# A change to a kernel

A Trainium2 kernel in raw Bass. Each change is traced through the code before it is run; then its result is given, and at the end why.

## The inputs

From the reference program:

~~~python
kernel_name = 'mk_xattn_ffn_d2_seqx_r4_6e1f30'
~~~

The reference program's inputs, by name, type and shape:

~~~text
x: float32 [16, 128, 256]
ctx_1024: float32 [16, 128, 256]
L0_xattn_igate_kernel: float32 [768, 8]
L0_xattn_igate_bias: float32 [8]
L0_xattn_fgate_kernel: float32 [768, 8]
L0_xattn_fgate_bias: float32 [8]
L0_ffn_gate_w: float32 [256, 8]
L0_ffn_gate_b: float32 [8]
L0_ffn_w1: float32 [8, 256, 1024]
L0_ffn_b1: float32 [8, 1024]
L0_ffn_w2: float32 [8, 1024, 256]
L0_ffn_b2: float32 [8, 256]
L1_xattn_Wq: float32 [256, 256]
L1_xattn_bq: float32 [256]
L1_xattn_Wv: float32 [256, 256]
L1_xattn_bv: float32 [256]
L1_ffn_qweights: int32 [6, 256, 256]
L1_ffn_scales: float32 [6, 256, 16]
L1_ffn_biases: float32 [6, 256]
L1_ffn_lora_a: float32 [6, 32, 256]
L1_ffn_lora_b: float32 [6, 256, 32]
L1_ffn_ln_gamma: float32 [3, 256]
L1_ffn_ln_beta: float32 [3, 256]
~~~

## The kernel

This version passes the check below. Parts that the changes do not touch are left out, as marked.

~~~python
from contextlib import ExitStack
import concourse.bass as bass
from concourse import mybir
P = 128
ALU = mybir.AluOpType
ACT = mybir.ActivationFunctionType
AX = mybir.AxisListType
F32 = mybir.dt.float32
F32R = mybir.dt.float32r
BF16 = mybir.dt.bfloat16
I32 = mybir.dt.int32
U32 = mybir.dt.uint32
# ... lines 13 to 17 left out
def mega_kernel(nc, x, ctx, igate_kernel, igate_bias, fgate_kernel, fgate_bias, gate_w, gate_b,
                w1, b1, w2, b2, Wq, bq, Wv, bv, qweights, scales, biases, lora_a, lora_b,
                ln_gamma, ln_beta, out):
    NB, S, D = x.shape
    NH = igate_kernel.shape[1]
    HD = D // NH
    E, _, FF = w1.shape
    NL, _, _ = qweights.shape
    NBLK = NL // 2
    R = lora_a.shape[1]
    T = NB * S
    DC, FC = D // P, FF // P
    CAP = int(CAP_FACTOR * T / E)
    SLOTS = E * CAP
    G = 4
    NG = NB // G
    GT = G * P
    HU = NH // 2
    HA = HD + 1
    MT = -(-CAP // P)
    MTAIL = CAP - (MT - 1) * P
    NS = D // GROUP
    assert S == P and NH * NB == P and DC == 2 and HU * HD == P and SLOTS % P == 0
    with ExitStack() as stack:
        def sb(name, shape, dt=F32):
            return stack.enter_context(nc.sbuf_tensor(name, shape, dt))
        def region(name, kilobytes):
            first = -(-nc.sbuf_base // 32) * 32
            sb(name, [P, kilobytes * 256])
            return first
        def place(name, first, shape, dt=F32):
            return nc.alloc_sbuf_tensor_at(name, shape, dt, offset=first)
        def sem(name):
            return stack.enter_context(nc.semaphore(name))
        slots_dram = nc.dram_tensor("slots_dram", (SLOTS, D), F32).ap()
        experts_dram = nc.dram_tensor("experts_dram", (SLOTS, D), F32).ap()
        xres = sb("xres", [P, NB, D])
# ... lines 55 to 65 stand in the diff
        gk_raw = sb("gk_raw", [P, 3 * DC, 2 * NH])
        gk_ctx = sb("gk_ctx", [P, DC, 2 * NH])
        gate_bias = sb("gate_bias", [2 * NH, 1])
        router_w = sb("router_w", [P, DC, E])
        router_b = sb("router_b", [P, E])
        wq_sb = sb("wq_sb", [P, DC, D])
        wv_sb = sb("wv_sb", [P, DC, D])
        bias_row = sb("bias_row", [P, NBLK, D])
# ... lines 74 to 76 left out
        lbT = place("lbT", mixed + 4 * KB, [R, 2, D])
        B1, GA, BE, BI, BQ, BV = 0, E * FC, E * FC + NBLK * DC, E * FC + 2 * NBLK * DC, \
            E * FC + (2 * NBLK + NL) * DC, E * FC + (2 * NBLK + NL) * DC + DC
        NROWS = BV + DC
        rows = sb("rows", [NROWS, P])
        cols = sb("cols", [P, NROWS])
# ... lines 83 to 104 left out
        gates_sb = place("gates_sb", mixed, [2 * NH, 2, GT])
# ... lines 106 to 110 left out
        neg_hi = place("neg_hi", mixed + 8 * KB, [P, NH, P], F32R)
        neg_lo = place("neg_lo", mixed + 12 * KB, [P, NH, P], F32R)
        scratch = place("scratch", weights, [P, 8 * GT])
        def view(buf, at, *shape):
            n = 1
            for s in shape:
                n *= s
            flat = buf[:, at:at + n]
            if len(shape) == 1:
                return flat
            names = "abcd"[:len(shape)]
            return flat.rearrange(f"p ({' '.join(names)}) -> p {' '.join(names)}",
                                  **dict(zip(names, shape)))
        decay = view(scratch, 0, 2, HU, P)
        cmat = view(scratch, 2 * GT, 2, HU, P)
        qblk = view(scratch, 4 * GT, 4, HU, P)
        xn = view(scratch, 6 * GT, 4, D)
        xn2 = place("xn2", mixed, [P, 8, D])
        work = place("work", weights + 16 * KB, [P, 8 * D])
        v_aug = sb("v_aug", [P, 2, NH, HA])
        sq = view(work, 0, NH, HD)
        yh = view(work, D, NH, HD)
        xn2T = view(work, 2 * D, 2, DC, P)
        heads_out = view(work, 4 * D, 2, NH, HA)
        gsc = place("gsc", weights + 24 * KB, [P, 8, P])
        wraw = place("wraw", weights + 16 * KB, [P, 2, DC, D], I32)
        wdeq = view(work, 4 * D, 2, DC, D)
        small = sb("small", [P, 8, NH])
        lg = sb("lg", [P, 2, E])
# ... lines 140 to 152 left out
        xin = place("xin", features, [P, 2, MT, D])
        xT_hi = place("xT_hi", features + 6 * KB, [P, DC, CAP], F32R)
        xT_lo = place("xT_lo", features + 9 * KB, [P, DC, CAP], F32R)
        h_hi = place("h_hi", features + 12 * KB, [P, FC, CAP], F32R)
        h_lo = place("h_lo", features + 22 * KB, [P, FC, CAP], F32R)
        w1_raw = place("w1_raw", raw, [P, DC, FF])
        w2_raw = place("w2_raw", raw + 8 * KB, [P, FC, D])
        w1_hi = place("w1_hi", weights, [P, DC, FF], F32R)
        w1_lo = place("w1_lo", weights + 8 * KB, [P, DC, FF], F32R)
        w2_hi = place("w2_hi", weights + 16 * KB, [P, FC, D], F32R)
        w2_lo = place("w2_lo", weights + 24 * KB, [P, FC, D], F32R)
        y_sb = place("y_sb", mixed, [P, 2, MT, D])
        h_ring = place("h_ring", mixed + 8 * KB, [P, 4, CAP])
        H2 = FC // 2
# ... lines 167 to 175 stand in the diff
        xn4 = view(scratch, 4 * D, 2, D)
        smax = sb("smax", [P, 2, 2])
        inv_sum = sb("inv_sum", [P, 2])
        bst34 = sb("bst34", [P, 2, 6])
        bag34 = sb("bag34", [P, 2, 2, 2])
        veps34 = sb("veps34", [P, 2, 2])
        rstd34 = sb("rstd34", [P, 2, 2])
        b1_cur = sb("b1_cur", [P, 2, FC])
        affine = sb("affine", [P, 2, DC])
        yb = place("yb", weights, [P, 2 * G, D])
        zn = place("zn", weights + 8 * KB, [P, 2 * G, D])
        a_f = place("a_f", weights + 16 * KB, [P, 2, DC, GT])
        w2c_hi = place("w2c_hi", weights + 24 * KB, [P, DC, D], F32R)
        w2c_lo = place("w2c_lo", weights + 26 * KB, [P, DC, D], F32R)
        hg_hi = place("hg_hi", mixed, [P, 2, DC, GT], F32R)
        hg_lo = place("hg_lo", mixed + 8 * KB, [P, 2, DC, GT], F32R)
        a_hi = place("a_hi", raw, [P, 2, DC, GT], F32R)
        a_lo = place("a_lo", raw + 8 * KB, [P, 2, DC, GT], F32R)
# ... lines 194 to 198 left out
        o_sb = place("o_sb", weights + 28 * KB, [P, 4, D])
        bank = [stack.enter_context(nc.psum_tensor(f"bank{i}", [P, 512], F32)) for i in range(8)]
        x_in = [sem(f"x_in{g}") for g in range(NG)]
        ctx_in = [sem(f"ctx_in{g}") for g in range(NG)]
        gk_in, rows_in, router_in, attnw_in, ffnw_in, b2_in, biasrow_in = (
            sem(n) for n in ("gk_in", "rows_in", "router_in", "attnw_in", "ffnw_in", "b2_in", "biasrow_in"))
# ... lines 205 to 216 left out
        dve_consts, cols_turned, cols_ready = sem("dve_consts"), sem("cols_turned"), sem("cols_ready")
# ... lines 218 to 227 left out
            sem(n) for n in ("lb_turned", "lb_copied", "wdeq_ready", "wT_done", "wT_copied"))
        vT_done, vT_copied = sem("vT_done"), sem("vT_copied")
        qblk_ready, vaug_ready = [sem("qblk_even"), sem("qblk_odd")], sem("vaug_ready")
        maxb_done, qk_done, exp_done, qblk_zeroed, c_ready, cv_done, heads_copied = (
            sem(n) for n in ("maxb_done", "qk_done", "exp_done", "qblk_zeroed", "c_ready", "cv_done", "heads_copied"))
        sq_ready, ms_ready, rms_ready, yh_ready, var2_ready, rstd2_ready, xn2_ready = (
            sem(n) for n in ("sq_ready", "ms_ready", "rms_ready", "yh_ready", "var2_ready", "rstd2_ready", "xn2_ready"))
        xn2_turned, xn2T_copied, logits_done, logits_read, mask_ready, rank_done, rank_read, dest_ready = (
# ... lines 236 to 242 stand in the diff
        gath_zeroed, x2_ready, wtop_ready = sem("gath_zeroed"), sem("x2_ready"), sem("wtop_ready")
        var34_ready, rstd34_ready, xn3_ready, xn3_turned, xn3T_copied, q_done, q_copied = (
            sem(n) for n in ("var34_ready", "rstd34_ready", "xn3_ready", "xn3_turned", "xn3T_copied", "q_done", "q_copied"))
        score_done, smax_ready, attn_ready, attn_turned, attnT_copied, ctxv_done = (
            sem(n) for n in ("score_done", "smax_ready", "attn_ready", "attn_turned", "attnT_copied", "ctxv_done"))
        x3_ready, xn4_ready, xn4_turned, h_ready = (
            sem(n) for n in ("x3_ready", "xn4_ready", "xn4_turned", "h_ready"))
        wT_lo_ready, hg_hi_ready, hg_lo_ready, a_hi_ready, a_lo_ready, shift5_ready = (
            sem(n) for n in ("wT_lo_ready", "hg_hi_ready", "hg_lo_ready", "a_hi_ready", "a_lo_ready", "shift5_ready"))
        w2cur_ready, yf_done, yb_ready, var5_ready, rstd5_ready, zn_ready, zn_turned, a_ready, y2_done = (
            sem(n) for n in ("w2cur_ready", "yf_done", "yb_ready", "var5_ready", "rstd5_ready", "zn_ready",
                             "zn_turned", "a_ready", "y2_done"))
# ... lines 255 to 263 stand in the diff
            xv = x.rearrange("t p d -> p t d")
            cv = ctx.rearrange("t p d -> p t d")
            for g in range(NG):
                sp.dma_start(xres[:, g * G:(g + 1) * G, :], xv[:, g * G:(g + 1) * G, :]).then_inc(x_in[g], 16)
                sp.dma_start(ctx_tok[:, g * G:(g + 1) * G, :], cv[:, g * G:(g + 1) * G, :]).then_inc(ctx_in[g], 16)
            for at, src in ((B1, b1), (GA, ln_gamma), (BE, ln_beta), (BI, biases)):
                n = src.shape[0] * src.shape[1] // P
                sp.dma_start(rows[at:at + n, :], src.rearrange("n (c p) -> (n c) p", p=P)).then_inc(rows_in, 16)
            sp.dma_start(rows[BQ:BQ + DC, :], bq.rearrange("(c p) -> c p", p=P)).then_inc(rows_in, 16)
            sp.dma_start(rows[BV:BV + DC, :], bv.rearrange("(c p) -> c p", p=P)).then_inc(rows_in, 16)
# ... lines 274 to 283 left out
            sp.dma_start(router_w[:, :, :], gate_w.rearrange("(c p) e -> p c e", p=P)).then_inc(router_in, 16)
            sp.dma_start(router_b[:, :], gate_b.partition_broadcast(P)).then_inc(router_in, 16)
            sp.dma_start(wq_sb[:, :, :], Wq.rearrange("(c p) n -> p c n", p=P)).then_inc(attnw_in, 16)
            sp.dma_start(wv_sb[:, :, :], Wv.rearrange("(c p) n -> p c n", p=P)).then_inc(attnw_in, 16)
# ... lines 288 to 297 left out
            def load_slots(e, j):
                rows_e = slots_dram[bass.ds(e * CAP, CAP), :]
                sp.dma_start(xin[:, j, 0:MT - 1, :],
                             rows_e[0:(MT - 1) * P, :].rearrange("(m p) d -> p m d", p=P)).then_inc(xin_in[j], 16)
                sp.dma_start(xin[0:MTAIL, j, MT - 1, :], rows_e[(MT - 1) * P:CAP, :]).then_inc(xin_in[j], 16)
            def store_rows(e, j):
                rows_e = experts_dram[bass.ds(e * CAP, CAP), :]
                sp.wait_ge(y_ready, MT * e + MT)
                sp.dma_start(rows_e[0:(MT - 1) * P, :].rearrange("(m p) d -> p m d", p=P),
                             y_sb[:, j, 0:MT - 1, :]).then_inc(y_out[j], 16)
                sp.dma_start(rows_e[(MT - 1) * P:CAP, :], y_sb[0:MTAIL, j, MT - 1, :]).then_inc(y_out[j], 16)
# ... lines 309 to 340 left out
        def _(pool):
# ... lines 342 to 397 left out
            for i in range(LAST):
# ... lines 399 to 425 left out
            def split_h(q, g):
                for c in range(DC):
                    pool.wait_ge(hg_hi_ready, DC * q + (c + 1))
                    pool.tensor_tensor(hg_lo[:, g % 2, c, :], hT[:, c, g * GT:(g + 1) * GT],
# ... lines 430 to 458 left out
        def _(act):
# ... lines 460 to 463 left out
            def copy_ctx(t):
                act.wait_ge(ctx_turned, t + 1)
                nc.scalar.copy(ctxT[:, :, t * P:(t + 1) * P],
                               bank[2 + t % 2][:, 0:D].rearrange("p (c s) -> p c s", c=DC)).then_inc(ctx_copied, 1)
            def copy_xT(t):
                act.wait_ge(x_turned, t + 1)
                nc.scalar.copy(xnT[:, :, t * P:(t + 1) * P],
                               bank[t % 2][:, 0:D].rearrange("p (c s) -> p c s", c=DC)).then_inc(x_copied, 1)
            def copy_gates(g):
# ... lines 473 to 477 left out
                nc.scalar.activation(gates_sb[:, g % 2, :], bank[4 + g % 2][0:2 * NH, :],
                                     ACT.Identity, bias=gate_bias[:, 0:1]).then_inc(gates_copied, 1)
# ... lines 480 to 486 left out
            def lora(l):
# ... lines 488 to 490 left out
                nc.scalar.copy(lbT[:, l % 2, :], bank[2 + l % 2][0:R, 0:D]).then_inc(lb_copied, 1)
            def ffn_weight(l):
                act.wait_ge(wT_done, l + 1)
                nc.scalar.copy(wT_hi[:, l, :, :], bank[l % 2][:, :].rearrange("p (c n) -> p c n", c=DC)).then_inc(wT_copied, 1)
            def v_with_ones(b):
# ... lines 496 to 498 left out
                nc.scalar.copy(v_aug[:, b % 2, :, 0:HD],
                               ctx_tok[:, b, :].rearrange("p (h d) -> p h d", h=NH)).then_inc(vaug_ready, 1)
            def query_blocks(u):
# ... lines 502 to 504 left out
                elif u == 0:
# ... lines 506 to 515 left out
            nc.scalar.activation(gsc[:, 4, :], gsc[:, 3, :], ACT.Ln, bias=1.0).then_inc(fln_ready, 1)
# ... lines 517 to 526 left out
            def decays(u):
# ... lines 528 to 532 left out
                for h in range(HU):
                    col = (HU * (u % 2) + h) * NB + b
                    nc.scalar.activation(decay[:, u % 2, h, :], bank[u % 2][:, h * P:(h + 1) * P], ACT.Exp,
                                         bias=gT[:, col:col + 1]).then_inc(exp_done, 1)
            def heads_from_psum(b):
# ... lines 538 to 540 left out
                nc.scalar.copy(heads_out[:, b % 2, :, :],
                               bank[4 + b % 2][:, 0:NH * HA].rearrange("p (h d) -> p h d", h=NH)).then_inc(heads_copied, 1)
                act.wait_ge(heads_copied, b + 1)
                if b >= 1:
                    act.wait_ge(ms_ready, b)
                nc.scalar.activation(sq[:, :, :], heads_out[:, b % 2, :, 0:HD], ACT.Square,
                                     scale=float(HD) ** -0.5).then_inc(sq_ready, 1)
            def copy_xn2T(b):
                act.wait_ge(xn2_turned, b + 1)
# ... lines 550 to 561 stand in the diff
                    act.wait_ge(cv_done, 2 * NB)
                else:
# ... lines 564 to 572 stand in the diff
                if i < NB:
                    decays(2 * i)
                if i + 1 < NB:
                    query_blocks(2 * i + 2)
                if i < NB:
                    decays(2 * i + 1)
                if 4 <= i < NB + 4:
# ... lines 580 to 593 stand in the diff
                for c in range(DC):
                    act.wait_ge(xin_turned, DC * e + (c + 1))
                    nc.scalar.copy(xT_hi[:, c, :], bank[4 + c][:, 0:CAP]).then_inc(xT_hi_ready, 1)
            def w2_first(e, k):
                act.wait_ge(w2_in, 16 * e + 16)
                if k == 0:
                    if isinstance(e, int) and e == 0:
                        act.wait_ge(logits_done, NB)
                    else:
                        act.wait_ge(y_done, MT * e)
                half = slice(k * H2, (k + 1) * H2)
                nc.scalar.copy(w2_hi[:, half, :], w2_raw[:, half, :]).then_inc(w2_hi_ready, 1)
            def hidden(e, j):
                act.wait_ge(b1_ready, e + 1)
                for f in range(FC):
# ... lines 609 to 611 left out
                    nc.scalar.activation(h_ring[:, f % 4, :], bank[f % 4][:, 0:CAP], ACT.Relu,
                                         bias=b1_cur[:, j, f:f + 1]).then_inc(relu_ready, 1)
                    if f % 4 == 3:
                        act.wait_ge(relu_ready, FC * e + (f + 1))
                        nc.scalar.copy(h_hi[:, f, :], h_ring[:, f % 4, :]).then_inc(h_hi_act, 1)
# ... lines 617 to 627 left out
            with act.Fori(1, E // 2 - 1) as k:
                for j in range(2):
                    expert(2 * k + j, j)
            expert(E - 2, 0)
            expert(E - 1, 1, follows=False)
            def split_h(q, g, source):
                act.wait_ge(h_ready, source)
                if not isinstance(q, int) or q >= 2:
# ... lines 636 to 651 stand in the diff
                    if b >= 2:
                        act.wait_ge(attn_turned, b - 1)
# ... lines 654 to 667 stand in the diff
                    if b >= 2:
                        act.wait_ge(ctxv_done, b - 1)
                    nc.scalar.copy(attnT[:, b % 2, :], bank[2][:, 0:P]).then_inc(attnT_copied, 1)
                if TO_NORM <= i:
                    b = i - TO_NORM
                    act.wait_ge(xn4_turned, b + 1)
                    nc.scalar.copy(hT[:, :, b * P:(b + 1) * P],
# ... lines 675 to 680 stand in the diff
                    nc.scalar.activation(zn[:, (g % 2) * G + t, :], yb[:, (g % 2) * G + t, :], ACT.Identity,
                                         bias=shift5[:, g % 2, t:t + 1],
                                         scale=rstd5[:, g % 2, t:t + 1]).then_inc(zn_ready, 1)
            def gelu(n, g, c):
                act.wait_ge(zn_turned, DC * n + (c + 1))
                nc.scalar.activation(a_f[:, g % 2, c, :], bank[2 + c][:, :], ACT.Gelu,
                                     bias=affine[:, 1, c:c + 1],
                                     scale=affine[:, 0, c:c + 1]).then_inc(a_ready, 1)
            def round_a(n, g, c):
                act.wait_ge(a_ready, DC * n + (c + 1))
                nc.scalar.copy(a_hi[:, g % 2, c, :], a_f[:, g % 2, c, :]).then_inc(a_hi_ready, 1)
# ... lines 692 to 710 left out
        def _(dve):
# ... lines 712 to 756 left out
            vec.tensor_copy(cols[:, :], bank[6][:, 0:NROWS]).then_inc(cols_ready, 1)
# ... lines 758 to 868 left out
                need("bag2")
                vec.tensor_scalar(veps2[:, b % 2:b % 2 + 1], bag2[:, b % 2, 1:2], LN_EPS, None,
                                  ALU.add).then_inc(var2_ready, 1)
            def norm2(b):
                dve.wait_ge(rstd2_ready, b + 1)
                if b >= 8:
                    dve.wait_ge(scattered[b % 8], 32 * (b // 8))
                vec.tensor_scalar(xn2[:, b % 8, :], xres[:, b, :], bag2[:, b % 2, 0:1], rstd2[:, b % 2:b % 2 + 1],
# ... lines 877 to 883 stand in the diff
                for k in range(2):
                    mark("max", vec.max(top_v[:, 2 * j + k, :], lg[:, k, :]))
            def largest_at(j):
                need("max")
                for k in range(2):
                    mark("at", vec.max_index(top_i[:, 2 * j + k, :], top_v[:, 2 * j + k, :], lg[:, k, :]))
            def chosen_no(j):
                need("at")
# ... lines 892 to 901 left out
                                               pick[:, j % 2, :, 1, :], ALU.add))
            def seen_1(j):
                need("mask")
                vec.tensor_tensor(seen_bf[:, 2 * j + 1, :], seen_bf[:, 2 * j, :], mask_bf[:, j % 2, 0, :],
                                  ALU.add).then_inc(mask_ready, 1)
            def seen_2(j):
                dve.wait_ge(mask_ready, j + 1)
                step(vec.tensor_tensor(seen_bf[:, 2 * j + 2, :], seen_bf[:, 2 * j + 1, :], mask_bf[:, j % 2, 1, :],
# ... lines 910 to 916 stand in the diff
            def rank_2(j):
                dve.wait_ge(rank_read, j + 1)
                mark("rank", vec.tensor_reduce(rank[:, :, :], picked[:, :, :, :], AX.X, ALU.add))
            def slot_1(j):
                need("rank")
                two = slice(2 * j, 2 * j + 2)
                step(vec.tensor_scalar(over[:, :, :], rank[:, :, :], float(CAP), DROPPED, ALU.is_gt, ALU.mult))
                mark("slot", vec.scalar_tensor_tensor(out=base[:, :, :], in0=topi[:, two, :], scalar=float(CAP),
# ... lines 925 to 936 left out
            for i in range(LAST):
                one = 2 <= i < NB + 2
                two = 3 <= i < NB + 3
                route = i % 2 == 0 and 6 <= i < NB + 6
                place = i % 2 == 1 and 7 <= i < NB + 7
                jr, jp = (i - 6) // 2, (i - 7) // 2
                if 0 < 2 * i - 1 < 2 * NB:
                    weigh(2 * i - 1)
                if 4 <= i < NB + 4:
# ... lines 946 to 953 stand in the diff
                    largest(jr)
                if one:
                    den_1(i - 2)
                if two:
                    scale_heads(i - 3)
                if route:
                    largest_at(jr)
                if one:
# ... lines 962 to 967 left out
                    add_heads(i - 3)
                if route:
                    chosen_no(jr)
                if i < NB:
                    weigh(2 * i)
                if one:
                    mean_square(i - 2)
                if route:
# ... lines 976 to 981 stand in the diff
                    both_masks(jr)
                if place:
                    rank_2(jp)
                if two:
                    aggr2(i - 3)
                if route:
                    seen_1(jr)
                if place:
                    slot_1(jp)
# ... lines 991 to 994 left out
                if place:
                    slot_2(jp)
# ... lines 997 to 1006 left out
            def slots_lo(e, j):
                vec.tensor_copy(b1_cur[:, j, :], cols[:, bass.ds(B1 + FC * e, FC)]).then_inc(b1_ready, 1)
# ... lines 1009 to 1028 left out
            def result(e, j, m):
                n = P if m < MT - 1 else MTAIL
                dve.wait_ge(y_done, MT * e + (m + 1))
                bb = b2_row[0:n, bass.ds(e, 1), :].rearrange("p a d -> p (a d)")
                vec.tensor_tensor(y_sb[0:n, j, m, :], bank[6 + (MT * j + m) % 2][0:n, 0:D], bb, ALU.add).then_inc(y_ready, 1)
# ... lines 1034 to 1067 left out
            def score_max(b):
                dve.wait_ge(score_done, b + 1)
# ... lines 1070 to 1085 left out
            def norm3(b):
                dve.wait_ge(rstd34_ready, b + 1)
                if b >= 2:
                    dve.wait_ge(xn3_turned, b - 1)
# ... lines 1090 to 1131 left out
            PER_GROUP = 2 * G
# ... lines 1133 to 1142 left out
            def variance5(n, g):
                at = base_steps + PER_GROUP * n
                dve.wait_ge(dve_step, at + G)
# ... lines 1146 to 1148 left out
                dve.wait_ge(dve_step, at + 2 * G)
# ... lines 1150 to 1159 left out
            def update(blk, n, g):
                for o in range(DC):
                    dve.wait_ge(y2_done, DC * n + (o + 1))
                    h = hT[:, o, g * GT:(g + 1) * GT]
                    vec.scalar_tensor_tensor(out=h, in0=bank[4 + o][:, :],
                                             scalar=cols[:, bass.ds(BI + DC + 2 * DC * blk + o, 1)], in1=h,
# ... lines 1166 to 1173 left out
            def set_affine(blk):
                for k, at in ((0, GA), (1, BE)):
                    vec.tensor_copy(affine[:, k, :], cols[:, bass.ds(at + DC * blk, DC)]).then_inc(affine_ready, 1)
# ... lines 1177 to 1221 left out
        def _(pe):
            mm = pe.matmul
            def turn(dst, src, n=P):
                return pe.transpose(dst, src, ident[0:n, 0:n])
            pe.wait_ge(consts, 12)
            def turn_ctx(t):
# ... lines 1228 to 1230 left out
                for c in range(DC):
                    ins = turn(bank[2 + t % 2][:, c * P:(c + 1) * P], ctx_tok[:, t, c * P:(c + 1) * P])
                ins.then_inc(ctx_turned, 1)
            def turn_x(t):
# ... lines 1235 to 1237 left out
                for c in range(DC):
                    ins = turn(bank[t % 2][:, c * P:(c + 1) * P], xn[:, t % 4, c * P:(c + 1) * P])
                ins.then_inc(x_turned, 1)
            def gates(g, k):
# ... lines 1242 to 1248 left out
                at, c = slice(g * GT, (g + 1) * GT), k % DC
                kernel, acts = (gk_raw, xnT) if k < DC else (gk_ctx, ctxT)
                ins = mm(bank[4 + g % 2][0:2 * NH, :], kernel[:, c, :], acts[:, c, at], start=(k == 0), stop=(k == 2 * DC - 1))
                if k == 2 * DC - 1:
                    ins.then_inc(gates_done, 1)
            def turn_gates(g):
                pe.wait_ge(gates_copied, g + 1)
                for t in range(G):
                    at = (g * G + t) * 2 * NH
                    turn(bank[7][:, at:at + 2 * NH], gates_sb[:, g % 2, t * P:(t + 1) * P], 2 * NH).then_inc(gates_tok_done, 1)
# ... lines 1259 to 1266 left out
            turn(bank[6][:, 0:NROWS], rows[:, :], NROWS).then_inc(cols_turned, 1)
            for k in range(2 * DC):
                gates(NG - 1, k)
            def turn_lora(l):
# ... lines 1271 to 1276 left out
                for c in range(DC):
                    ins = turn(bank[2 + l % 2][0:R, c * P:(c + 1) * P], lb_sb[:, l, c, :])
                ins.then_inc(lb_turned, 1)
            def weight(l):
# ... lines 1281 to 1286 left out
                for c in range(DC):
                    at = c * D
                    mm(bank[l % 2][:, at:at + D], la_sb[:, l, c * P:(c + 1) * P], lbT[:, l % 2, :],
                       start=True, stop=True)
                    for o in range(DC):
                        ins = mm(bank[l % 2][:, at + o * P:at + (o + 1) * P], wdeq[:, l % 2, o, c * P:(c + 1) * P],
# ... lines 1293 to 1298 left out
            for k in range(2):
                turn(bank[5][:, k * P:(k + 1) * P],
                     gates_tok[:, k * NH:(k + 1) * NH, :].rearrange("p h b -> p (h b)")).then_inc(gates_turned, 1)
            for l in range(NL):
# ... lines 1303 to 1305 left out
                if l == 1:
                    pe.wait_ge(gsum_ready, 1)
                    turn(bank[4][:, 0:P], gsc[:, 6, :]).then_inc(glim_turned, 1)
                if l == 3:
                    pe.wait_ge(lim_ready, 1)
                    turn(bank[5][:, 0:P], gsc[:, 0, :]).then_inc(glim_turned, 1)
            def max_rows(u):
# ... lines 1313 to 1318 left out
                mm(bank[u % 2][:, :], ident_bf[:, :], causal_bf[:, :, :].rearrange("p h i -> p (h i)"),
                   start=True, stop=False)
                for k, part in enumerate((neg_hi, neg_lo)):
                    ins = mm(bank[u % 2][:, :], seq_sel[:, b:b + 1].to_broadcast([P, P]),
# ... lines 1323 to 1325 left out
            def keys_queries(u):
# ... lines 1327 to 1330 left out
                mm(bank[2 + u % 2][:, :], ctxT[:, u % 2, b * P:(b + 1) * P],
                   qblk[:, u % 4, :, :].rearrange("p h i -> p (h i)"),
                   start=True, stop=True).then_inc(qk_done, 1)
            def values(u):
                b = u // 2
                pe.wait_ge(c_ready, u + 1)
                pe.wait_ge(vaug_ready, b + 1)
                if b >= 2:
                    pe.wait_ge(heads_copied, b - 1)
                else:
                    pe.wait_ge(glim_copied, 1)
                for h in range(HU):
                    hh = HU * (u % 2) + h
                    ins = mm(bank[4 + b % 2][:, hh * HA:(hh + 1) * HA], cmat[:, u % 2, h, :],
                             v_aug[:, b % 2, hh, :], start=True, stop=True)
                ins.then_inc(cv_done, 1)
            def turn_xn2(b):
                pe.wait_ge(xn2_ready, b + 1)
                if b == 0:
# ... lines 1350 to 1395 stand in the diff
                    values(2 * i - 2)
                if i < NB:
                    max_rows(2 * i + 1)
                if 5 <= i < NB + 5:
                    logits(i - 5)
                if i % 2 == 1 and 7 <= i < NB + 7:
                    ranks((i - 7) // 2)
                if i < NB:
                    keys_queries(2 * i)
                if 1 <= i <= NB:
                    values(2 * i - 1)
                if i + 1 < NB:
                    max_rows(2 * i + 2)
                if 4 <= i < NB + 4:
# ... lines 1410 to 1424 stand in the diff
                        n = P if m < MT - 1 else MTAIL
                        ins = turn(bank[4 + c][:, m * P:m * P + n], xin[0:n, j, m, c * P:(c + 1) * P], n)
                    ins.then_inc(xin_turned, 1)
            def hidden(e, j, first=False):
                pe.wait_ge(w1_lo_ready, DC * e + DC)
                pe.wait_ge(xT_lo_ready, DC * e + DC)
                for f in range(FC):
                    if first and f < 4:
# ... lines 1433 to 1436 left out
                    dst, fs = bank[f % 4][:, 0:CAP], slice(f * P, (f + 1) * P)
                    for c in range(DC):
                        mm(dst, w1_hi[:, c, fs], xT_hi[:, c, :], start=(c == 0), stop=False)
                        mm(dst, w1_hi[:, c, fs], xT_lo[:, c, :], start=False, stop=False)
                        ins = mm(dst, w1_lo[:, c, fs], xT_hi[:, c, :], start=False, stop=(c == DC - 1))
                    ins.then_inc(h_done, 1)
            def results(e, j, first=False):
                for m in range(MT):
# ... lines 1445 to 1451 stand in the diff
                    for f in range(FC):
                        if m == 0:
                            pe.wait_ge(h_lo_ready, FC * e + (f + 1))
                            pe.wait_ge(w2_lo_ready, 2 * e + (f // H2 + 1))
                        mm(dst, h_hi[:, f, ms], w2_hi[:, f, :], start=(f == 0), stop=False)
                        mm(dst, h_hi[:, f, ms], w2_lo[:, f, :], start=False, stop=False)
                        ins = mm(dst, h_lo[:, f, ms], w2_hi[:, f, :], start=False, stop=(f == FC - 1))
                    ins.then_inc(y_done, 1)
# ... lines 1460 to 1476 left out
            def three(dst, parts, start, stop):
                x, x_low, w, w_low = parts
                mm(dst, x, w, start=start, stop=False)
                mm(dst, x, w_low, start=False, stop=False)
                return mm(dst, x_low, w, start=False, stop=stop)
# ... lines 1482 to 1490 left out
                    ins.then_inc(yf_done, 1)
            def score(b):
                pe.wait_ge(q_copied, DC * (b + 1))
                if b < 2:
                    pe.wait_ge(relu_ready, E * FC)
                else:
                    pe.wait_ge(attn_ready, b - 1)
                for c in range(DC):
# ... lines 1499 to 1514 stand in the diff
                    if b == 0:
                        pe.wait_ge(xT_lo_ready, E * DC)
                    else:
                        pe.wait_ge(xn3T_copied, b)
# ... lines 1519 to 1536 stand in the diff
                    if b >= 1:
                        pe.wait_ge(attnT_copied, b)
                    turn(bank[2][:, 0:P], attn[:, b % 2, :]).then_inc(attn_turned, 1)
                if TO_NORM <= i:
                    b = i - TO_NORM
                    pe.wait_ge(xn4_ready, b + 1)
                    if b >= 1:
                        pe.wait_ge(h_ready, b)
                    for c in range(DC):
                        ins = turn(bank[5][:, c * P:(c + 1) * P], xn4[:, b % 2, c * P:(c + 1) * P])
                    ins.then_inc(xn4_turned, 1)
# ... lines 1548 to 1553 stand in the diff
            def turn_zn(n, g):
                pe.wait_ge(zn_ready, G * n + G)
                if not isinstance(n, int) or n:
                    pe.wait_ge(a_ready, DC * n)
                for c in range(DC):
                    for t in range(G):
                        ins = turn(bank[2 + c][:, t * P:(t + 1) * P], zn[:, (g % 2) * G + t, c * P:(c + 1) * P])
                    ins.then_inc(zn_turned, 1)
            def product(blk, n, g):
# ... lines 1563 to 1572 left out
            def turn_h(g):
                for t in range(g * G, (g + 1) * G):
# ... lines 1575 to 1579 left out
                    for c in range(DC):
                        ins = turn(bank[6 + t % 2][:, c * P:(c + 1) * P], hT[:, c, t * P:(t + 1) * P])
# ... lines 1582 to 1618 left out
~~~

## The check

Each version is built for the chip and then run in the instruction-level simulator with its race detector on. The run must end, and the outputs must be finite and agree with the reference within bounds. A version can fail by a data race, a semaphore race, a deadlock, NaN or inf, wrong values, a read of memory that it has not written, or a refusal by the build. The simulator fills memory that was never written with NaN and refuses most reads of bytes that still belong to an earlier tile.

## Change 1, to the kernel above

~~~diff
--- before.py
+++ after.py
@@ -55,11 +55,11 @@
         ctx_tok = sb("ctx_tok", [P, NB, D])
         v_tok = ctx_tok
         KB = 1024
-        features, weights, raw, mixed = region("features", 32), region("weights", 32), region("raw", 16), region("mixed", 16)
+        features, weights, raw, mixed = region("features", 48), region("weights", 32), region("raw", 16), region("mixed", 16)
         xnT = place("xnT", features, [P, DC, T])
-        ctxT = place("ctxT", features + 16 * KB, [P, DC, T])
+        vT = place("vT", features + 16 * KB, [P, DC, T])
+        ctxT = place("ctxT", features + 32 * KB, [P, DC, T])
         hT = xnT
-        vT = sb("vT", [P, DC, T])
         wT_hi = sb("wT_hi", [P, NL, DC, D], F32R)
         wT_lo = sb("wT_lo", [P, NL, DC, D], F32R)
         b2_row = sb("b2_row", [P, E, D])
@@ -167,9 +167,8 @@
         FIRST_BANK = (6, 7, 0, 1)
         TO_SCORE, TO_ATTEND, TO_NORM = 3, 4, 5
         gath = place("gath", raw, [P, 4, 2, D])
-        ctx_flat = ctxT.rearrange("p c t -> p (c t)")
-        xn3T = view(ctx_flat, 0, 2, DC, P)
-        qT = view(ctx_flat, 4 * P, 2, DC, P)
+        xn3T = place("xn3T", weights + 16 * KB, [P, 2, DC, P])
+        qT = place("qT", weights + 18 * KB, [P, 2, DC, P])
         xn3 = view(scratch, 0, 2, D)
         attn = view(scratch, 2 * D, 2, P)
         attnT = view(scratch, 3 * D, 2, P)
@@ -236,7 +235,7 @@
             sem(n) for n in ("xn2_turned", "xn2T_copied", "logits_done", "logits_read", "mask_ready",
                              "rank_done", "rank_read", "dest_ready"))
         topdiff_ready, topexp_ready = sem("topdiff_ready"), sem("topexp_ready")
-        vtok_turned, vtok_copied = sem("vtok_turned"), sem("vtok_copied")
+        vtok_copied = sem("vtok_copied")
         xin_turned, xT_hi_ready, xT_lo_ready, h_done, relu_ready, y_done, y_ready = (
             sem(n) for n in ("xin_turned", "xT_hi_ready", "xT_lo_ready", "h_done", "relu_ready", "y_done", "y_ready"))
         h_hi_act, h_hi_dve, h_lo_ready = sem("h_hi_act"), sem("h_hi_dve"), sem("h_lo_ready")
@@ -255,9 +254,6 @@
         b1_ready, affine_ready, memset_done = sem("b1_ready"), sem("affine_ready"), sem("memset_done")
         fin_turned, fin_ready = sem("fin_turned"), sem("fin_ready")
         LAST = NB + 8
-        VTOK_AT = {NB + 2: (0, 1), NB + 3: (2, 3, 4), NB + 4: (5, 6, 7), NB + 5: (8, 9, 10), NB + 6: (11, 12, 13),
-                   NB + 7: (14, 15)}
-        assert sum(len(v) for v in VTOK_AT.values()) == NB and NG * DC * DC == NB
         block = stack.enter_context(nc.Block())
         @block.sync
         def _(sp):
@@ -550,12 +546,6 @@
                 if b >= 2:
                     act.wait_ge(logits_done, b - 1)
                 nc.scalar.copy(xn2T[:, b % 2, :, :], bank[6][:, 0:D].rearrange("p (c s) -> p c s", c=DC)).then_inc(xn2T_copied, 1)
-            def copy_vT(n):
-                g, o = n // DC, n % DC
-                act.wait_ge(vT_done, n + 1)
-                act.wait_ge(cols_ready, 1)
-                nc.scalar.activation(vT[:, o, g * GT:(g + 1) * GT], bank[7][:, :], ACT.Identity,
-                                     bias=cols[:, BV + o:BV + o + 1]).then_inc(vT_copied, 1)
             def w1_first(e):
                 act.wait_ge(w1_in, 16 * e + 16)
                 if isinstance(e, int) and e == 0:
@@ -564,9 +554,6 @@
                     act.wait_ge(h_done, FC * e)
                 for c in range(DC):
                     nc.scalar.copy(w1_hi[:, c, :], w1_raw[:, c, :]).then_inc(w1_hi_ready, 1)
-            def copy_vtok(b):
-                act.wait_ge(vtok_turned, b + 1)
-                nc.scalar.copy(v_tok[:, b, :], bank[4 + b % 2][:, 0:D]).then_inc(vtok_copied, 1)
             for i in range(LAST):
                 if 2 <= i < NB + 2:
                     heads_from_psum(i - 2)
@@ -580,14 +567,8 @@
                     copy_xn2T(i - 4)
                 if i + 1 < NB:
                     v_with_ones(i + 1)
-                if i % DC == 1 and 3 <= i <= NB + 1:
-                    copy_vT(i // DC - 1)
-                for b in VTOK_AT.get(i - 1, ()):
-                    copy_vtok(b)
                 if i == NB + 5:
                     w1_first(0)
-            for b in VTOK_AT[LAST - 1]:
-                copy_vtok(b)
             act.wait_ge(topdiff_ready, 1)
             nc.scalar.activation(wtop[:, :, 0], wtop[:, :, 1], ACT.Exp).then_inc(topexp_ready, 1)
             def slots_hi(e):
@@ -636,16 +617,26 @@
                     act.wait_ge(yf_done, G * q - G)
                 for c in range(DC):
                     nc.scalar.copy(hg_hi[:, g % 2, c, :], hT[:, c, g * GT:(g + 1) * GT]).then_inc(hg_hi_ready, 1)
+            def copy_vT(n):
+                g, o = n // DC, n % DC
+                act.wait_ge(vT_done, n + 1)
+                act.wait_ge(cols_ready, 1)
+                nc.scalar.activation(vT[:, o, g * GT:(g + 1) * GT], bank[7][:, :], ACT.Identity,
+                                     bias=cols[:, BV + o:BV + o + 1]).then_inc(vT_copied, 1)
+            copy_vT(0)
+            copy_vT(1)
             for j in range(2):
                 act.wait_ge(y_out[j], 32 * (E // 2))
             for i in range(NB + TO_NORM):
-                if 1 <= i <= NB:
-                    b = i - 1
-                    act.wait_ge(xn3_turned, b + 1)
+                if 2 <= i < NB + 2:
+                    b = i - 2
+                    act.wait_ge(q_done, b + 1)
                     if b >= 2:
-                        act.wait_ge(q_done, b - 1)
-                    nc.scalar.copy(xn3T[:, b % 2, :, :],
-                                   bank[4][:, 0:D].rearrange("p (c s) -> p c s", c=DC)).then_inc(xn3T_copied, 1)
+                        act.wait_ge(score_done, b - 1)
+                    for o in range(DC):
+                        nc.scalar.activation(qT[:, b % 2, o, :], bank[6][:, o * P:(o + 1) * P], ACT.Identity,
+                                             bias=cols[:, BQ + o:BQ + o + 1]).then_inc(q_copied, 1)
+                    nc.scalar.copy(v_tok[:, b, :], bank[6][:, D:2 * D]).then_inc(vtok_copied, 1)
                 if TO_SCORE <= i < NB + TO_SCORE:
                     b = i - TO_SCORE
                     act.wait_ge(smax_ready, b + 1)
@@ -654,14 +645,13 @@
                     nc.scalar.activation(attn[:, b % 2, :], bank[b % 2][:, 0:P], ACT.Exp,
                                          bias=smax[:, 0, b % 2:b % 2 + 1],
                                          accum_out=smax[:, 1, b % 2:b % 2 + 1]).then_inc(attn_ready, 1)
-                if 2 <= i < NB + 2:
-                    b = i - 2
-                    act.wait_ge(q_done, b + 1)
+                if 1 <= i <= NB:
+                    b = i - 1
+                    act.wait_ge(xn3_turned, b + 1)
                     if b >= 2:
-                        act.wait_ge(score_done, b - 1)
-                    for o in range(DC):
-                        nc.scalar.activation(qT[:, b % 2, o, :], bank[6 + b % 2][:, o * P:(o + 1) * P], ACT.Identity,
-                                             bias=cols[:, BQ + o:BQ + o + 1]).then_inc(q_copied, 1)
+                        act.wait_ge(q_done, b - 1)
+                    nc.scalar.copy(xn3T[:, b % 2, :, :],
+                                   bank[4][:, 0:D].rearrange("p (c s) -> p c s", c=DC)).then_inc(xn3T_copied, 1)
                 if TO_SCORE <= i < NB + TO_SCORE:
                     b = i - TO_SCORE
                     act.wait_ge(attn_turned, b + 1)
@@ -675,6 +665,8 @@
                                    bank[5][:, 0:D].rearrange("p (c s) -> p c s", c=DC)).then_inc(h_ready, 1)
                     if b == G or b == 2 * G:
                         split_h(b // G - 1, b // G - 1, b)
+                if i % 2 == 1 and 3 <= i <= NB - G + 1:
+                    copy_vT(i // 2 + 1)
             def normalise(n, g):
                 act.wait_ge(shift5_ready, n + 1)
                 for t in range(G):
@@ -877,7 +869,7 @@
                                   ALU.subtract, ALU.mult).then_inc(xn2_ready, 1)
             def add_router_bias(j):
                 dve.wait_ge(logits_done, 2 * j + 2)
-                vec.tensor_tensor(lg[:, :, :], bank[6][:, D:D + 2 * E].rearrange("p (b e) -> p b e", b=2),
+                vec.tensor_tensor(lg[:, :, :], bank[7][:, 0:2 * E].rearrange("p (b e) -> p b e", b=2),
                                   router_b[:, :].unsqueeze(1).to_broadcast([P, 2, E]), ALU.add).then_inc(logits_read, 1)
             def largest(j):
                 dve.wait_ge(logits_read, j + 1)
@@ -910,7 +902,7 @@
                                        ALU.add))
             def rank_1(j):
                 dve.wait_ge(rank_done, j + 1)
-                ranks = bank[6][:, D + 64:D + 64 + 2 * E].rearrange("p (b e) -> p b e", b=2)
+                ranks = bank[7][:, 64:64 + 2 * E].rearrange("p (b e) -> p b e", b=2)
                 for k in range(TOP_K):
                     ins = vec.tensor_tensor(picked[:, :, k, :], pick[:, j % 2, :, k, :], ranks, ALU.mult)
                 ins.then_inc(rank_read, 1)
@@ -946,8 +938,6 @@
                     norm2(i - 4)
                 if route:
                     add_router_bias(jr)
-                if place:
-                    rank_1(jp)
                 if one:
                     sum_squares(i - 2)
                 if route:
@@ -976,6 +966,8 @@
                     chosen_mask(jr)
                 if two:
                     stats2(i - 3)
+                if place:
+                    rank_1(jp)
                 if i + 1 < NB:
                     query_blocks(2 * i + 3, (2, 3))
                 if route:
@@ -1350,46 +1342,27 @@
                     pe.wait_ge(cols_ready, 1)
                 else:
                     pe.wait_ge(xn2T_copied, b)
-                if b >= 2 and b % 2 == 0:
-                    pe.wait_ge(logits_read, b // 2)
-                if b >= 3 and b % 2 == 1:
-                    pe.wait_ge(rank_read, b // 2)
                 for c in range(DC):
                     ins = turn(bank[6][:, c * P:(c + 1) * P], xn2[:, b % 8, c * P:(c + 1) * P])
                 ins.then_inc(xn2_turned, 1)
             def logits(b):
                 pe.wait_ge(xn2T_copied, b + 1)
                 pe.wait_ge(router_in, 32)
-                at = D + b % 2 * E
+                if b >= 2 and b % 2 == 0:
+                    pe.wait_ge(logits_read, b // 2)
+                if b >= 3 and b % 2 == 1:
+                    pe.wait_ge(rank_read, b // 2)
+                at = b % 2 * E
                 for c in range(DC):
-                    ins = mm(bank[6][:, at:at + E], xn2T[:, b % 2, c, :], router_w[:, c, :],
+                    ins = mm(bank[7][:, at:at + E], xn2T[:, b % 2, c, :], router_w[:, c, :],
                              start=(c == 0), stop=(c == DC - 1))
                 ins.then_inc(logits_done, 1)
             def ranks(j):
                 pe.wait_ge(mask_ready, j + 1)
-                dst = bank[6][:, D + 64:D + 64 + 2 * E]
+                dst = bank[7][:, 64:64 + 2 * E]
                 mm(dst, tri_bf[:, :], mask_bf[:, j % 2, :, :].rearrange("p b e -> p (b e)"), start=True, stop=False)
                 mm(dst, ones_bf[:, :], seen_bf[:, 2 * j:2 * j + 2, :].rearrange("p b e -> p (b e)"),
                    start=False, stop=True).then_inc(rank_done, 1)
-            def attn_values(n, c):
-                g, o = n // DC, n % DC
-                if n == 0:
-                    pe.wait_ge(attnw_in, 32)
-                elif c == 0:
-                    pe.wait_ge(vT_copied, n)
-                ins = mm(bank[7][:, :], wv_sb[:, c, o * P:(o + 1) * P], ctxT[:, c, g * GT:(g + 1) * GT],
-                         start=(c == 0), stop=(c == DC - 1))
-                if c == DC - 1:
-                    ins.then_inc(vT_done, 1)
-            def turn_vT(b):
-                pe.wait_ge(vT_copied, DC * (b // G + 1))
-                if b >= 2:
-                    pe.wait_ge(vtok_copied, b - 1)
-                else:
-                    pe.wait_ge(heads_copied, NB)
-                for c in range(DC):
-                    ins = turn(bank[4 + b % 2][:, c * P:(c + 1) * P], vT[:, c, b * P:(b + 1) * P])
-                ins.then_inc(vtok_turned, 1)
             max_rows(0)
             for i in range(LAST):
                 if 1 <= i <= NB:
@@ -1410,15 +1383,11 @@
                     turn_xn2(i - 4)
                 if i < NB:
                     keys_queries(2 * i + 1)
-                if 1 <= i <= NB:
-                    attn_values((i - 1) // DC, (i - 1) % DC)
-                for b in VTOK_AT.get(i, ()):
-                    turn_vT(b)
             def turn_slots(e, j, first=False):
                 pe.wait_ge(xin_in[j], 16 * e - 16 * j + 32)
                 for c in range(DC):
                     if first:
-                        pe.wait_ge(vtok_copied, NB)
+                        pe.wait_ge(heads_copied, NB)
                     else:
                         pe.wait_ge(xT_lo_ready, DC * e - DC + (c + 1))
                     for m in range(MT):
@@ -1445,7 +1414,6 @@
                     n = P if m < MT - 1 else MTAIL
                     if first and m < 2:
                         pe.wait_ge(rank_read, NB // 2)
-                        pe.wait_ge(vT_copied, NG * DC)
                     else:
                         pe.wait_ge(y_ready, MT * e + m - 1)
                     dst, ms = bank[6 + (MT * j + m) % 2][0:n, 0:D], slice(m * P, m * P + n)
@@ -1499,16 +1467,47 @@
                     ins = mm(bank[b % 2][:, 0:P], qT[:, b % 2, c, :],
                              vT[:, c, b * P:(b + 1) * P], start=(c == 0), stop=(c == DC - 1))
                 ins.then_inc(score_done, 1)
+            def attn_values(n, c):
+                g, o = n // DC, n % DC
+                if n == 0 and c == 0:
+                    pe.wait_ge(attnw_in, 32)
+                    pe.wait_ge(y_ready, E * MT)
+                elif c == 0:
+                    pe.wait_ge(vT_copied, n)
+                ins = mm(bank[7][:, :], wv_sb[:, c, o * P:(o + 1) * P], ctxT[:, c, g * GT:(g + 1) * GT],
+                         start=(c == 0), stop=(c == DC - 1))
+                if c == DC - 1:
+                    ins.then_inc(vT_done, 1)
+            for n in range(DC):
+                for c in range(DC):
+                    attn_values(n, c)
             for i in range(NB + TO_NORM):
                 if TO_SCORE <= i < NB + TO_SCORE:
                     score(i - TO_SCORE)
                 if TO_ATTEND <= i < NB + TO_ATTEND:
                     b = i - TO_ATTEND
                     pe.wait_ge(attnT_copied, b + 1)
-                    pe.wait_ge(vtok_copied, NB)
+                    pe.wait_ge(vtok_copied, b + 1)
                     if b >= 1:
                         pe.wait_ge(x3_ready, b)
                     mm(bank[3][:, 0:D], attnT[:, b % 2, :], v_tok[:, b, :], start=True, stop=True).then_inc(ctxv_done, 1)
+                if 2 <= i < NB + 2:
+                    b = i - 2
+                    pe.wait_ge(xn3T_copied, b + 1)
+                    if b == 0:
+                        pe.wait_ge(y_ready, E * MT)
+                    else:
+                        pe.wait_ge(vtok_copied, b)
+                    pe.wait_ge(vT_copied, DC * (b // G + 1))
+                    for c in range(DC):
+                        turn(bank[6][:, D + c * P:D + (c + 1) * P], vT[:, c, b * P:(b + 1) * P])
+                    for o in range(DC):
+                        for c in range(DC):
+                            ins = mm(bank[6][:, o * P:(o + 1) * P], wq_sb[:, c, o * P:(o + 1) * P],
+                                     xn3T[:, b % 2, c, :], start=(c == 0), stop=(c == DC - 1))
+                    ins.then_inc(q_done, 1)
+                if 1 <= i <= NB - G:
+                    attn_values(DC + (i - 1) // 2, (i - 1) % 2)
                 if 1 <= i <= NB:
                     b = i - 1
                     pe.wait_ge(xn3_ready, b + 1)
@@ -1519,18 +1518,6 @@
                     for c in range(DC):
                         ins = turn(bank[4][:, c * P:(c + 1) * P], xn3[:, b % 2, c * P:(c + 1) * P])
                     ins.then_inc(xn3_turned, 1)
-                if 2 <= i < NB + 2:
-                    b = i - 2
-                    pe.wait_ge(xn3T_copied, b + 1)
-                    if b < 2:
-                        pe.wait_ge(y_ready, E * MT)
-                    else:
-                        pe.wait_ge(q_copied, DC * (b - 1))
-                    for o in range(DC):
-                        for c in range(DC):
-                            ins = mm(bank[6 + b % 2][:, o * P:(o + 1) * P], wq_sb[:, c, o * P:(o + 1) * P],
-                                     xn3T[:, b % 2, c, :], start=(c == 0), stop=(c == DC - 1))
-                    ins.then_inc(q_done, 1)
                 if TO_SCORE <= i < NB + TO_SCORE:
                     b = i - TO_SCORE
                     pe.wait_ge(attn_ready, b + 1)
@@ -1548,6 +1535,8 @@
                 if i == NB + TO_NORM - 2:
                     pe.wait_ge(attn_ready, NB)
                     pe.wait_ge(q_copied, NB * DC)
+                    pe.wait_ge(vtok_copied, NB)
+                    pe.wait_ge(vT_copied, NG * DC)
                     first(0, 0, 0)
             pe.wait_ge(attnT_copied, NB)
             pe.wait_ge(x3_ready, NB)
~~~

### Trace

1. The diff, in order.
 - Region `features` grows from 32 to 48 KB. `vT` goes to features+16 KB, `ctxT` to features+32 KB, and the separate 16 KB `vT` tensor is dropped.
 - `xn3T` and `qT` leave `ctxT` for weights+16 KB and weights+18 KB.
 - `vtok_turned` and the table `VTOK_AT` are removed.
 - ACT: `copy_vT` and `copy_vtok` leave the first loop. `copy_vT(0)` and `copy_vT(1)` come after the experts; in the attention loop the q copy also writes `v_tok`, the `xn3T` copy moves behind the exp, and `copy_vT(i // 2 + 1)` ends odd trips.
 - DVE: logits and ranks are read from bank 7, and `rank_1` moves behind `stats2`.
 - PE: logits and ranks write bank 7; their read guards move from `turn_xn2` to `logits`; `attn_values` and `turn_vT` leave the first loop.
 - PE: `turn_slots` waits on `heads_copied`, and `results` loses its `vT_copied` wait.
 - PE: `attn_values` enters the attention phase, the q block uses bank 6 alone and comes before the xn3 turn, and waits are added before `first(0, 0, 0)`.

2. Constants. NB=16 (the removed table sums to NB), G=4, NG=4, DC=2, D=256, T=2048. `w1_raw` fills 8 KB, so FF=1024 and FC=8. `h_hi` has 10 KB for 8·CAP floats, so CAP≤320. `[P, DC, T]` takes 2·2048·4 = 16384 bytes. The region gains 16 KB and the old tensor gives back 16 KB, so space does not grow.

3. Does `vT` collide with expert data? It covers features 16 to 32 KB, over `h_hi` (12 to 22) and `h_lo` (22 to 32). The first write is `copy_vT(0)`, behind `vT_done`, and PE issues that matmul after `pe.wait_ge(y_ready, E * MT)`. Every expert result has then been read out, so every matmul on `h_hi` and `h_lo` is complete. `ctxT` at 32 to 48 KB is clear of all printed expert buffers. No overlap is live.

4. `xn3T` and `qT` take weights 16 to 20 KB, where `w2_hi` lay and `a_f` comes later. The first write waits on `xn3_turned`, a PE instruction behind all the expert matmuls. The Trainium skill's TensorE page states that matmuls start and complete in program order, so the `w2_hi` reads are over. `a_f` is written after `zn_turned`, and those turns follow the whole attention loop on PE. Lines 194 to 198 are left out and may place more buffers; the printed ones are separate in time.

5. Bank 7 during routing: can PE write while DVE reads?
 - Logits 0 and 1 are written at i=5 and 6, and DVE reads them for j=0. Logits 2 at i=7 waits `logits_read` 1.
 - Ranks 0 follows at i=7 and `rank_1(0)` reads it. Logits 3 at i=8 waits `rank_read` 1.
 - Middle: logits 8 waits `logits_read` 4, then ranks 3 is issued, and logits 9 waits `rank_read` 4.
 - Last: ranks 7 at i=21 waits `mask_ready` 8, which follows `logits_read` 8 on DVE through `largest`.
 Each group runs start to stop with no other group between, so the whole-bank clearing of written bits described on the Trainium skill's PSUM page harms no open sum. The guards hold.

6. Does moving `rank_1` stall? Logits 3 on PE at i=8 needs DVE's i=7 work, which includes `weigh(14)`. That needs `keys_queries(14)`, issued on PE at i=7. No circle. `rank_2` still waits on `rank_read` and comes later.

7. Expert start. `turn_slots(first)` writes banks 4 and 5 after `heads_copied` NB, so ACT's reads there are finished. `results(first)` at m=1 writes bank 7 after `rank_read` 8, and nothing else in the new first loop uses bank 7. The removed `vT_copied` wait has no remaining subject there.

8. Attention, before the loop. PE issues `attn_values(0,0)` and `(0,1)`. `attn_values(1,0)` waits `vT_copied` 1, met by `copy_vT(0)`, which ACT issues before its loop and before the `y_out` wait. `copy_vT(1)` follows. `vT_copied` = 2.

9. Trips i=1 and 2.
 - PE i=1: `attn_values(2,0)` waits `vT_copied` 2, met; then the xn3 turn for b=0, `xn3_turned` = 1.
 - ACT i=1: waits `xn3_turned` 1, copies `xn3T`.
 - PE i=2: q block b=0 waits `xn3T_copied` 1, `y_ready` and `vT_copied` 2, all met. `attn_values(2,1)` raises `vT_done` to 3. The xn3 turn for b=1 gives `xn3_turned` = 2.
 - ACT i=2: q copies and `v_tok` for b=0, then `xn3_turned` 2, copy of `xn3T` b=1.
 ACT has not issued `copy_vT(2)`: its condition is `i % 2 == 1 and 3 <= i`, so it comes at i=3. `vT_copied` remains 2.

10. Trip i=3 on PE, in code order: `score(0)`; q block b=1 (waits `xn3T_copied` 2 and `vtok_copied` 1, both reachable); then `attn_values(DC + (3 - 1) // 2, 0)` = `attn_values(3, 0)`. With c=0 it runs `pe.wait_ge(vT_copied, n)`, so `vT_copied` ≥ 3. Only after it comes the block `if 1 <= i <= NB`, whose turn for b=2 raises `xn3_turned` to 3; the attn turn for b=0 comes later still.

11. Can ACT deliver the third `vT_copied`? ACT i=3 in order: q copy b=1 (`q_done` 2, issued by PE before its wait); exp b=0 (`smax_ready` 1, which depends on `score(0)`); then b=2 with `act.wait_ge(xn3_turned, b + 1)`, that is 3. `copy_vT(3 // 2 + 1)` = `copy_vT(2)` stands at the end of the trip, behind that wait and also behind `act.wait_ge(attn_turned, b + 1)` with b=0.
 PE's wait for `vT_copied` 3 needs ACT past `xn3_turned` 3, and `xn3_turned` 3 is raised by PE only after that same wait.

12. Could another source break the circle? `vT_copied` is raised only in `copy_vT`: twice before the loop, and next at i=3. The only printed increment of `xn3_turned` is the turn at the end of its block, once per trip: b=0, 1, 2 at i=1, 2, 3. Both are in-order instruction streams, so neither can pass its wait. Queue depth does not help, because PE's reordering moves only weight loads ahead, as the TensorE page has it.

13. Remaining places. In bank 6 of the q block, two turns write columns 256 to 511 and the q groups write 0 to 255 one after another; the start flags clear bits, not data. ACT reads both after `q_done`, and the next block waits `vtok_copied` b, raised by the last ACT read. The `v_tok` write over `ctx_tok` comes long after that buffer's printed readers. `copy_vT` would cover n=2 to 7 at i=3 to 13, matching `attn_values`, so the totals agree; only the order is circular.

14. Weighing. The routing move to bank 7 and the new placements close by their waits. The circle at attention trip i=3 rests on fixed program order and exact counts, so it holds on every schedule, and no earlier fault appears in the printed lines. The forecast is that PE and ACT stop there, PE on `vT_copied` ≥ 3 and ACT on `xn3_turned` ≥ 3.

Verdict before the run: it deadlocks (chance of passing: 3 in 100).

### Result

The version deadlocked.

~~~text
DeadlockException: Deadlock detected!
simulate(): machine quiescent with 12 timeline(s) still parked — deadlock:
  Core 0: PE waits for ACT, ACT waits for PE.
  The program has branches, so an instruction said to be still to come may never run.
  Core 0: PE is stuck at I-6531 (Matmult, kernel.py:1477): vT_copied (Sem176) is 2 and must be >= 3. ACT I-1747 (Activation, kernel.py:624) would add 1, but comes 4 instructions after I-1741, where ACT is stuck; 5 more instructions would add to it.
  Core 0: ACT is stuck at I-1741 (EventSemaphore, just before kernel.py:653): xn3_turned (Sem221) is 2 and must be >= 3. PE I-6535 (Matmult, kernel.py:1217) would add 1, but comes 3 instructions after I-6531, where PE is stuck; 13 more instructions would add to it.
  Core 0: SP is stuck at I-255 (DMACopy, kernel.py:333): fin_ready (Sem254) is 0 and must be >= 1. DVE I-4474 (TensorTensor, kernel.py:1164) would add 1, but comes 428 instructions after I-3627, where DVE is stuck; 15 more instructions would add to it.
  Core 0: PL is stuck at I-591 (TensorTensor, kernel.py:429): var34_ready (Sem218) is 4 and must be >= 5. DVE I-3645 (TensorScalarPtr, kernel.py:1120) would add 1, but comes 10 instructions after
~~~

## Trying a fix

Steps 10 and 11 found this circle: PE at I-6531 has `vT_copied` 2 and needs 3; ACT at I-1741 has `xn3_turned` 2 and needs 3. `copy_vT(2)` must precede that ACT wait and the `attn_turned` wait, so the repair opens the odd trip with it.

~~~diff
--- before.py
+++ after.py
@@ -629,4 +629,6 @@
                 act.wait_ge(y_out[j], 32 * (E // 2))
             for i in range(NB + TO_NORM):
+                if i % 2 == 1 and 3 <= i <= NB - G + 1:
+                    copy_vT(i // 2 + 1)
                 if 2 <= i < NB + 2:
                     b = i - 2
@@ -666,6 +668,4 @@
                     if b == G or b == 2 * G:
                         split_h(b // G - 1, b // G - 1, b)
-                if i % 2 == 1 and 3 <= i <= NB - G + 1:
-                    copy_vT(i // 2 + 1)
             def normalise(n, g):
                 act.wait_ge(shift5_ready, n + 1)
~~~

In odd trip i, `copy_vT(i // 2 + 1)` needs only the `attn_values` that PE issued in trip i-1, and it supplies exactly the count that PE's trip i awaits. The last copy, 7 at i=13, precedes the q block's need of 8 at i=14. No space or total changes. What remains is a race or overlap hidden behind the stop, likely only in left-out placements or DVE lines; the printed guards hold, so a pass is likelier. Chance of passing: 85 in 100.

The patched version passed the check.

The pass confirms the reordering in the simulator; the patched version was not run on a chip. It cures the fault and gives up no part of the change, though the q copies and the exp of those trips now follow `copy_vT`. "needs only" is not exact: `copy_vT` also has `act.wait_ge(cols_ready, 1)`. Nor does trip 13 await its count: 8 is first needed at i=14. Moving `attn_values` to the end of PE's trip would likely serve too, untested.

## Why change 1 failed

An in-order stream cannot reach an increment behind a wait that this increment must release; the code and the message both bear this out. Before the change `copy_vT` also came late in ACT's odd trips, but `attn_values` came late in PE's trip, behind the turns and products that ACT awaited.

A chip would hang too (not run): matmuls stay in program order and ScalarE is strict FIFO, and the weight loads that the TensorE may pull ahead, as in step 12, raise neither semaphore.

The trace in hindsight. The forecast of a deadlock was right. Steps 10 and 11 decided it, and step 12 excluded other sources; its counts match the message, since 8 copies less 2 done and 1 pending leave 5 more, and 16 turns less 2 and 1 leave 13. Step 4 rested partly on left-out lines and said so. The patched version keeps the bank 7 routing, the `vT` placement and the bank 6 block unchanged, so the simulator accepts those there; for the chip that is not run. The trace named no second fault, and the pass shows none.

To carry over. When work is interleaved into a loop shared by two in-order engines, write both engines' waits and increments in order, starting with the first trip where the preloaded count runs out, and check that no increment stands behind a wait that its partner can release only after it has received that increment.
